# Two-layer relational graph convolution with residuals and layer normalisation

A Trainium2 kernel in raw Bass, and a series of changes to it. Each change is traced through the code, then its result is given.

For each layer the tensor engine multiplies node features by the relation weights, the scalar engine copies the products from PSUM into staging buffers, and DMAs store them in `products`. The pool engine gathers the product rows of each tile of 128 edges into a ring of 100 slots. The scalar engine weighs them, the tensor engine scatters them through one-hot matmuls into windows of 128 nodes, and the vector engine adds each step into `aggT`. While the first layer is still being summed, slots interleaved with the batches turn finished windows into second-layer features, products and root terms through three buffers of `hnew` and `slot_stage`; unused slots point at dummy windows past the real ones. Counting semaphores between the engines order all of this, and `link` makes the vector engine wait for its own instruction.

## The inputs

The reference program's inputs, by name, type and shape:

~~~text
x: float32 [12500, 128]
src: int32 [200000]
dst: int32 [200000]
edge_type_8: int32 [200000]
L0_gnn_basis: float32 [2, 8, 128, 128]
L0_gnn_comp: float32 [2, 8, 8]
L0_gnn_root: float32 [2, 128, 128]
L0_gnn_bias: float32 [2, 128]
~~~

## The kernel

This version passes the check below. Parts that the changes do not touch are left out, as marked.

~~~python
import numpy as np
import concourse.bass as bass
from concourse import mybir
from concourse.alu_op_type import AluOpType as ALU
from contextlib import ExitStack
F32 = mybir.dt.float32
I32 = mybir.dt.int32
BF16 = mybir.dt.bfloat16
ACT = mybir.ActivationFunctionType
P = 128
EPS = 1e-5
COUNT_BITS = 4095
TRUE_BY_SCHEDULE = "the schedule on the chip takes them from counts of tiles and windows, bounded by the shapes"
def build(nc, x, srcT, src_tail, etT, et_tail, dst_ends, dst, et, basis, comp, root, bias, out):
    N, H = x.shape
    E = dst.shape[0]
    LAYERS, RELS, BASES = comp.shape
    R = 128
    TILES = -(-E // R)
    FULL = E // R
    TAIL = E - FULL * R
    assert TAIL
    WIN = P
    WINDOWS = -(-N // WIN)
    BATCH = 8
    BATCHES = -(-(TILES + WINDOWS - 1) // BATCH)
    GROUPS = -(-BATCHES * BATCH // P)
    RING = 100
    HALF = RING // 2
    FLIGHT = 10
    GROUP = 5
    LAG = RING - FLIGHT
    ROUNDS = TILES // RING
    REST = TILES - ROUNDS * RING
    assert REST and ROUNDS >= 4 and HALF % FLIGHT == 0
    ROWS = 125
    COLS = E // ROWS
    assert ROWS * COLS == E
    TROWS = -(-TILES // P)
    TLAST = TILES - (TROWS - 1) * P
    CH = 512
    CHUNKS = -(-N // CH)
    SPAN = 2
    assert SPAN * P >= P + WINDOWS
    BIG = 100000.0
    assert max(TILES, GROUPS * P) <= COUNT_BITS
    NODE_TILES = -(-N // P)
    STAGES = 6
    UNROLL = 6
    SLOT_BUFS = 3
    SPARSE = 192
    DENSE = 2
    assert SPARSE % UNROLL == 0 and UNROLL // 2 == SLOT_BUFS and SPARSE < BATCHES
    slot_batch = [b for b in range(1, SPARSE, 2)] + [b for b in range(SPARSE, BATCHES) for _ in range(DENSE)]
    IN_LOOP = len(slot_batch)
    DUMMY = WINDOWS
    COMPLETE_AT_LEAST = [min(WINDOWS, max(0, b * BATCH - (TILES - 1))) for b in slot_batch]
    SLOTS = max([WINDOWS] + [i + 1 + WINDOWS - c for i, c in enumerate(COMPLETE_AT_LEAST)])
    assert SLOTS > IN_LOOP and BATCHES * BATCH - (TILES - 1) >= WINDOWS
    NODES = (WINDOWS + SLOT_BUFS) * WIN
    def width(c):
        return min(CH, N - c * CH)
    def parts(c):
        return [(k, min(P, width(c) - k)) for k in range(0, width(c), P)]
    def pieces(c):
        whole = width(c) // P * P
        return [q for q in ((0, P, whole), (whole, width(c) - whole, H)) if q[1] and q[2]]
    keys = nc.dram_tensor("keys", (TILES, R), F32).ap()
    counts = nc.dram_tensor("counts", (TILES, R), F32).ap()
    products = [nc.dram_tensor(f"products{n}", ((N, NODES)[n] * RELS, H), F32).ap() for n in range(LAYERS)]
    slot_col = nc.dram_tensor("slot_col", (SLOTS + 1, 1), I32).ap()
    idxT = nc.dram_tensor("idxT", (R, TILES), I32).ap()
    step_tile = nc.dram_tensor("step_tile", (GROUPS * P, 2), I32).ap()
    step_col = nc.dram_tensor("step_col", (GROUPS * P, 1), I32).ap()
    OFF0 = 13
    tile_step = nc.dram_tensor("tile_step", (16 + TROWS * P, 1), I32).ap()
    with ExitStack() as ctx:
        def sb(name, shape, dt=F32):
            return ctx.enter_context(nc.sbuf_tensor(name, shape, dt))
        def sem(name):
            return ctx.enter_context(nc.semaphore(name))
# ... lines 82 to 87 left out
        W = sb("W", [P, LAYERS, RELS * H])
        onehot = sb("onehot", [P, 2 * BATCH, P])
        S = sb("S", [P, 2, BATCH * P])
# ... lines 91 to 119 left out
        NB = 8
# ... lines 121 to 124 left out
        bank = [ctx.enter_context(nc.psum_tensor(f"bank{i}", [P, 512], F32)) for i in range(8)]
        PB = 2
# ... lines 127 to 129 left out
        def carve(n):
            nonlocal a
            v = aggT[0:ROWS, a:a + n]
            a += n
            return v
# ... lines 135 to 214 left out
        def move_rows(eng, dram, sbuf, c, to_dram, done):
            whole = width(c) // P * P
            for lo, n, w in ((0, P, whole), (whole, width(c) - whole, width(c) - whole)):
                if w:
                    d = dram[c * CH + lo:c * CH + lo + w, :].rearrange("(t p) f -> p t f", p=n)
                    s = sbuf[0:n, lo:lo + w // n * H].rearrange("p (t f) -> p t f", f=H)
                    eng.dma_start(*((d, s) if to_dram else (s, d))).then_inc(done, 16)
        def store_rows(eng, dram, sbuf, c, done):
            move_rows(eng, dram, sbuf, c, True, done)
        def moves(c):
            return (width(c) >= P) + (width(c) % P > 0)
        def stores(k, upto=CHUNKS):
            return sum(moves(c) for c in range(k, upto, 4))
        def over_batches(eng, body, slots_of=None):
            for b in range(UNROLL):
                body(b, b, b >= 2)
                if slots_of and b % 2:
                    slots_of(b, b // 2, 1)
            turns = (SPARSE if slots_of else BATCHES) // UNROLL
            with eng.Fori(1, turns) as i:
                for u in range(UNROLL):
                    body(i * UNROLL + u, u, True)
                    if slots_of and u % 2:
                        slots_of(i * UNROLL + u, i * SLOT_BUFS + u // 2, 1, (u // 2, i))
            for b in range(turns * UNROLL, BATCHES):
                body(b, b % UNROLL, True)
                if slots_of:
                    slots_of(b, slot_batch.index(b), DENSE)
        def last_slots(slots_of):
            for j in range(IN_LOOP, SLOTS, BATCH):
                slots_of(BATCHES, j, min(BATCH, SLOTS - j))
        def buffer_of(j, known):
            return known or (j % SLOT_BUFS, j // SLOT_BUFS)
        def slot_columns(engine, j, n):
            _, cols = nc.values_load_multi_w_load_instructions(
                slot_col[bass.ds(j, n), :].rearrange("s a -> a s"), engines=[engine],
                min_val=0, max_val=(DUMMY + SLOT_BUFS - 1) * WIN, skip_runtime_bounds_check_because=TRUE_BY_SCHEDULE)
            return cols
        def by_pool(L, c):
            return L.n == 1 and c % 2 == 1
        def nodes(c):
            return slice(c * CH, c * CH + width(c))
        def wait_made(eng, L, c):
            pool = sum(by_pool(L, k) for k in range(c + 1))
            if pool:
                eng.wait_ge(L.made_pool, pool)
            eng.wait_ge(L.made, c + 1 - pool)
        def tile_nodes_of(i):
            return slice(i * P, min(N, i * P + P))
        def stored_count(q):
            return len(range(q, NODE_TILES, STAGES))
        def tiles_of(c):
            return range(c * (CH // P), min(NODE_TILES, (c + 1) * (CH // P)))
        T_BANKS = (4, 5, 6, 7)
        LEAD = 8
        PER_CHUNK = RELS * BASES // LEAD
# ... lines 271 to 283 left out
        def factors(dve, v, c, link):
            q, m = c % NB, len(parts(c))
            dve.wait_ge(var_ready, c + 1)
            dve.wait_ge(std_ready, c + 1)
            link(v.reciprocal(rstd[:, q, 1, 0:m], rstd[:, q, 0, 0:m]))
            v.scalar_tensor_tensor(rstd[:, q, 2, 0:m], moments[:, q, 0:m, 0], -1.0, rstd[:, q, 1, 0:m],
                                   ALU.mult, ALU.mult).then_inc(ln_ready, 1)
        block = ctx.enter_context(nc.Block())
        @block.gpsimd
        def _(pool):
# ... lines 294 to 304 left out
            with nc.allow_non_contiguous_dma(reason="tables by step"):
                g.dma_start(tile_step[OFF0:OFF0 + TROWS * P, :].rearrange("(t j) a -> t (j a)", j=P), sched_i[:]
                            ).then_inc(tables_out, 16)
                g.dma_start(step_tile.rearrange("(g p) c -> p g c", p=P), stile[:]).then_inc(tables_out, 16)
                g.dma_start(step_col.rearrange("(g p) a -> p (g a)", p=P), scol[:]).then_inc(tables_out, 16)
                pool.wait_ge(tables_out, 48)
                g.dma_start(complete_i[:, 0:SPARSE // 2],
                            step_col.rearrange("(b s) a -> a b s", s=2 * BATCH)[:, 0:SPARSE // 2, BATCH]).then_inc(cols_in, 16)
                g.dma_start(complete_i[:, SPARSE // 2:SPARSE // 2 + BATCHES - SPARSE],
                            step_col.rearrange("(b s) a -> a b s", s=BATCH)[:, SPARSE:BATCHES, 0]).then_inc(cols_in, 16)
            pool.wait_ge(pairs_ready, 1)
            for half, (of_tiles, of_edges) in enumerate(((keys, key), (counts, count))):
                flat = of_tiles.rearrange("t k -> (t k)")
                g.dma_start(flat[0:E].rearrange("(p c) -> p c", p=ROWS), of_edges).then_inc(pairs_out, 16)
                g.dma_start(flat[E:].rearrange("(a c) -> a c", a=1), pad_row[:, half, :]).then_inc(pairs_out, 16)
            pool.wait_ge(pairs_out, 64)
            for k in range(GROUPS):
                if k >= 2:
                    pool.wait_ge(pair_got[k % 2], 32 * (k // 2))
                for half, of_tiles in enumerate((keys, counts)):
                    g.indirect_dma_start(out=pair_in[:, k, half], out_offset=None, in_=of_tiles,
                                         in_offset=bass.IndirectOffsetOnAxis(ap=idxg[:, k:k + 1], axis=0)
                                         ).then_inc(pair_got[k % 2], 16)
            pool.wait_ge(slots_ready, 1)
            g.dma_start(slot_col.rearrange("(a j) c -> a (j c)", a=1), slot_i).then_inc(slots_out, 16)
            def gather(L, slot, index):
                g.indirect_dma_start(out=ring[0:R, slot * P:(slot + 1) * P], out_offset=None, in_=products[L.n],
                                     in_offset=bass.IndirectOffsetOnAxis(ap=index, axis=0)
                                     ).then_inc(L.got[slot // GROUP % (FLIGHT // GROUP)], 16)
            def turn(L, t):
                for slot in range(RING):
                    if slot % HALF == 0:
                        pool.wait_ge(L.idx_in[slot // HALF], 16 * (t + 1))
                        pool.nop(nofuse=True)
                    if slot % GROUP:
                        pass
                    elif isinstance(t, int) and t == 0:
                        if slot >= FLIGHT:
                            pool.wait_ge(L.landed, slot + GROUP - FLIGHT)
                    else:
                        pool.wait_ge(L.landed, t * RING + (slot + GROUP - FLIGHT))
                        pool.nop(nofuse=True)
                    gather(L, slot, idx[0:R, slot // HALF, slot % HALF:slot % HALF + 1])
            for L in layers:
                if L.n == 0:
                    pool.wait_ge(slots_out, 16)
                    for q in range(STAGES):
                        pool.wait_ge(L.stored[q], 16 * stored_count(q))
                else:
                    pool.wait_ge(layers[0].weighted, BATCHES * BATCH)
                    _, needed = nc.values_load_multi_w_load_instructions(
                        slot_col[SLOTS:SLOTS + 1, :].rearrange("s a -> a s"), engines=[mybir.EngineType.Pool],
                        min_val=1, max_val=SLOTS, skip_runtime_bounds_check_because=TRUE_BY_SCHEDULE)
                    pool.wait_ge(slot_landed, needed[0] & COUNT_BITS)
                    pool.nop(nofuse=True)
                turn(L, 0)
                with pool.Fori(1, ROUNDS) as t:
                    turn(L, t)
                pool.wait_ge(rest_in, 16)
                for slot in range(REST):
                    if slot % GROUP == 0:
                        pool.wait_ge(L.landed, ROUNDS * RING + slot + GROUP - FLIGHT)
                    gather(L, slot, idx_rest[0:R, slot:slot + 1])
            L = layers[1]
            pool.wait_ge(L.added, BATCHES * BATCH)
            mine_c = [c for c in range(CHUNKS) if by_pool(L, c)]
            for i in range(len(mine_c) + 1):
                if i < len(mine_c):
                    w = nodes(mine_c[i])
                    g.tensor_scalar(aggT[:, w], aggT[:, w], 0.0, None, ALU.max).then_inc(L.relu_made, 1)
                if i:
                    w = nodes(mine_c[i - 1])
                    pool.wait_ge(L.relu_made, i)
                    g.tensor_tensor(hT[:, w], hT[:, w], aggT[:, w], ALU.add).then_inc(L.made_pool, 1)
        @block.sync
        def _(sp):
            def load_idx(L, chunk, k):
                sp.dma_start(idx[0:R, k], idxT[:, bass.ds(chunk * HALF, HALF)]).then_inc(L.idx_in[k], 16)
# ... lines 383 to 391 left out
            with nc.allow_non_contiguous_dma(reason="one element of each tile of edges"):
# ... lines 393 to 396 left out
                sp.dma_start(tile_nodes[TROWS - 1:TROWS, 0, TLAST - 1:TLAST],
                             dst[(TILES - 1) * R:(TILES - 1) * R + 1].rearrange("(a b) -> a b", a=1)).then_inc(tiles_in, 16)
            def ends_at(k, first, rows, cols, to):
                sp.dma_start(to, dst_ends[k, first:first + rows * cols].rearrange("(t j) -> t j", j=cols)).then_inc(tiles_in, 16)
            t = TROWS - 1
            ends_at(0, 0, t, P, tile_nodes[0:t, 0, :])
# ... lines 403 to 406 left out
            sp.dma_start(basis_sb[:, 1], basis[1].rearrange("b i o -> i b o")).then_inc(weights_in, 16)
            sp.dma_start(rootW[:], root.rearrange("l i o -> i l o")).then_inc(weights_in, 16)
            with nc.allow_non_contiguous_dma(reason="bias by feature"):
                sp.dma_start(biasT[:], bias.rearrange("l o -> o l")).then_inc(weights_in, 16)
# ... lines 411 to 413 left out
            sp.dma_start(idx_rest[0:R, :], idxT[:, ROUNDS * RING:TILES]).then_inc(rest_in, 16)
            def store_products(L):
                for i in range(NODE_TILES):
                    w = tile_nodes_of(i)
                    sp.wait_ge(L.staged, 2 * i + 2)
                    sp.dma_start(products[L.n].rearrange("(n r) f -> n (r f)", r=RELS)[w, :],
                                 stage[0:w.stop - w.start, i % STAGES, :]).then_inc(L.stored[i % STAGES], 16)
            def pass_on(L, i, n, free, landings):
                if free:
# ... lines 423 to 426 left out
                for k in range(0, n, GROUP):
                    of = min(GROUP, n - k)
                    if free:
                        sp.wait_ge(L.weighted, done[k // GROUP] & COUNT_BITS)
                        sp.nop(nofuse=True)
                    sp.wait_ge(L.got[k // GROUP], landings * GROUP - 16 * (GROUP - of))
                    sp.sem_inc(L.landed, of)
            def turn(L, t, reload=(True, True), first=False):
                for half in range(2):
                    for k in range(HALF // FLIGHT):
                        at = half * HALF + k * FLIGHT
                        landings = 16 * (t * (RING // FLIGHT) + (at // FLIGHT + 1))
                        if first and at == LAG:
                            sp.wait_ge(tables_out, 48)
                        pass_on(L, t * RING + at, FLIGHT, not first or at >= LAG, landings)
                    if reload[half]:
                        load_idx(L, 2 * t + 2 + half, half)
            for L in layers:
                if L.n == 0:
                    store_products(L)
                turn(L, 0, first=True)
                with sp.Fori(1, ROUNDS - 1) as t:
                    turn(L, t)
                turn(L, ROUNDS - 1, reload=(False, False))
                for i in range(0, REST, FLIGHT):
                    pass_on(L, ROUNDS * RING + i, min(FLIGHT, REST - i), True, 16 * ((ROUNDS * RING + i) // FLIGHT + 1))
                if L.n == 0:
                    load_idx(layers[1], 0, 0)
                    load_idx(layers[1], 1, 1)
# ... lines 456 to 461 left out
        def _(act):
            s = nc.scalar
            act.dma_start(compB[:], comp.rearrange("l r b -> (l r b)").rearrange("(a n) -> a n", a=1)
                          .to_broadcast([P, LAYERS * RELS * BASES])).then_inc(comp_in, 16)
            for c in range(4):
                move_rows(act, x, x_in[:, c], c, False, x_loaded[c])
            def scale_diag(n):
                if n == 0:
                    act.wait_ge(comp_in, 16)
                    act.wait_ge(const_done, 1)
                if n >= 8:
                    act.wait_ge(diag_used, n - 7)
                s.activation(diag[:, n % 8], ident[:], ACT.Copy, scale=compB[:, n:n + 1]).then_inc(diag_made, 1)
            def keep_w(q):
                act.wait_ge(w_summed, q + 1)
                s.activation(W[:, q // 2, q % 2 * 512:(q % 2 + 1) * 512], bank[4 + q % 2][:], ACT.Copy).then_inc(w_kept, 1)
            def keep_x(c):
                act.wait_ge(x_turned, c + 1)
                s.activation(hT[:, c * CH:c * CH + width(c)], bank[c % 2][:, 0:width(c)], ACT.Copy).then_inc(x_kept, 1)
                if c + 4 < CHUNKS:
                    move_rows(act, x, x_in[:, c % 4], c + 4, False, x_loaded[c % 4])
            def keep_product(L, i):
                n = tile_nodes_of(i).stop - i * P
                if i >= STAGES:
                    act.wait_ge(L.stored[i % STAGES], 16 * (i // STAGES))
                for half in range(2):
                    j = 2 * i + half
                    act.wait_ge(L.multiplied, j + 1)
                    s.activation(stage[0:n, i % STAGES, half * 512:(half + 1) * 512],
                                 bank[T_BANKS[j % len(T_BANKS)]][0:n, :], ACT.Copy).then_inc(L.staged, 1)
            def start_agg(L, c):
                act.wait_ge(L.root_made, c + 1)
                s.activation(aggT[:, c * CH:c * CH + width(c)], bank[c % 2][:, 0:width(c)], ACT.Identity,
                             bias=biasT[:, L.n:L.n + 1]).then_inc(L.agg_ready, 1)
            for c in range(LEAD):
                for n in range(c * PER_CHUNK, (c + 1) * PER_CHUNK):
# ... lines 498 to 512 left out
            for k in range(GROUPS):
                act.wait_ge(table_turned, k + 1)
                s.activation(relnorm[0:R, :, k * P:(k + 1) * P], bank[6 + k % 2][0:R, 0:2 * P].rearrange("p (t s) -> p t s", t=2),
                             ACT.Copy).then_inc(table_kept, 1)
            for c in range(CHUNKS):
                start_agg(layers[0], c)
            def weigh_batch(L, b, u, late):
                _, v = nc.values_load_multi_w_load_instructions(
                    step_tile[bass.ds(b * BATCH, BATCH), :].rearrange("(a s) c -> a (s c)", a=1),
                    engines=[mybir.EngineType.Activation], min_val=0, max_val=(RING - 1) * P,
                    skip_runtime_bounds_check_because=TRUE_BY_SCHEDULE)
                for k in range(BATCH):
                    if k % 4 == 0:
                        act.wait_ge(L.landed, v[2 * (k + 3)] & COUNT_BITS)
                        act.nop(nofuse=True)
                        if late:
                            act.wait_ge(L.scattered, 2 * (b - 2) + k // 4 + 1)
                    s.activation(rows[0:R, u % 2 * BATCH + k, :], ring[0:R, bass.ds(v[2 * k + 1], P)], ACT.Copy,
                                 scale=relnorm[0:R, 1, bass.ds(b * BATCH + k, 1)]).then_inc(L.weighted, 1)
            def keep_slots(b, first, n, known=None):
                L = layers[1]
                cols = slot_columns(mybir.EngineType.Activation, first, n)
                for k in range(n):
                    j, (q, turn) = first + k, buffer_of(first + k, known)
                    if known or j >= SLOT_BUFS:
                        act.wait_ge(L.stored[q], turn * 16)
                        act.sem_inc(slot_landed, 1)
                    for half in range(2):
                        act.wait_ge(L.multiplied, j * 2 + half + 1)
                        s.activation(slot_stage[q][:, half * 512:(half + 1) * 512], bank[4 + half][:], ACT.Copy
                                     ).then_inc(L.staged, 1)
                    act.wait_ge(L.root_made, j + 1)
                    s.activation(aggT[:, bass.ds(cols[k], WIN)], bank[6][:, 0:WIN], ACT.Identity,
                                 bias=biasT[:, L.n:L.n + 1]).then_inc(L.agg_ready, 1)
                    act.wait_ge(L.staged, j * 2 + 2)
                    act.dma_start(products[1].rearrange("(n r) f -> n (r f)", r=RELS)[bass.ds(cols[k], WIN), :],
                                  slot_stage[q]).then_inc(L.stored[q], 16)
            act.wait_ge(tables_out, 48)
            act.wait_ge(slots_out, 16)
            over_batches(act, lambda b, u, late: weigh_batch(layers[0], b, u, late), keep_slots)
            last_slots(keep_slots)
            for j in range(SLOTS, SLOTS + SLOT_BUFS):
                act.wait_ge(layers[1].stored[j % SLOT_BUFS], 16 * (j // SLOT_BUFS))
                act.sem_inc(slot_landed, 1)
            over_batches(act, lambda b, u, late: weigh_batch(layers[1], b, u, late))
            act.wait_ge(layers[1].scattered, 2 * BATCHES)
            for c in range(4):
                move_rows(act, x, final_x[:, c], c, False, x_again[c])
            def deviation(c):
                q, m = c % NB, len(parts(c))
                act.wait_ge(var_ready, c + 1)
                s.activation(rstd[:, q, 0, 0:m], moments[:, q, 0:m, 1], ACT.Sqrt, bias=epsc[:]).then_inc(std_ready, 1)
                if c + 4 < CHUNKS:
                    move_rows(act, x, final_x[:, c % 4], c + 4, False, x_again[c % 4])
            def normalise(c):
                q, o = c % NB, c % 4
                act.wait_ge(ln_ready, c + 1)
                if c >= 4:
                    act.wait_ge(out_done[o], 16 * stores(o, c))
                for i, (k, n) in enumerate(parts(c)):
                    last = s.activation(rows_out[0:n, o, k:k + H], bank[q][0:n, k:k + H], ACT.Identity,
                                        bias=rstd[0:n, q, 2, i:i + 1], scale=rstd[0:n, q, 1, i:i + 1])
                last.then_inc(ln_done, 1)
# ... lines 576 to 581 left out
        def _(pe):
            t = nc.tensor
            pe.wait_ge(const_done, 1)
            def turn_x(c):
                pe.wait_ge(x_loaded[c % 4], 16 * stores(c % 4, c + 1))
                if c >= 2:
                    pe.wait_ge(x_kept, c - 1)
                for k, n in parts(c):
                    last = t.transpose(bank[c % 2][:, k:k + n], x_in[0:n, c % 4, k:k + H], ident[0:n, 0:n])
                last.then_inc(x_turned, 1)
# ... lines 592 to 604 left out
            def multiply(L, i):
                w, banks = tile_nodes_of(i), T_BANKS
                for half in range(2):
                    j = 2 * i + half
                    if j >= len(banks):
                        pe.wait_ge(L.staged, j - len(banks) + 1)
                    t.matmul(bank[banks[j % len(banks)]][0:w.stop - w.start, :], hT[:, w],
                             W[:, L.n, half * 512:(half + 1) * 512], start=True, stop=True).then_inc(L.multiplied, 1)
            def root_product(L, c):
                if c >= 2:
                    pe.wait_ge(L.agg_ready, c - 1)
                t.matmul(bank[c % 2][:, 0:width(c)], rootW[:, L.n, :], hT[:, c * CH:c * CH + width(c)],
                         start=True, stop=True).then_inc(L.root_made, 1)
            def turn_bounds():
                pe.wait_ge(bounds_to_pe, 1)
                for k in range(4):
                    last = t.transpose(bank[2][0:RELS, k * P:k * P + ROWS], bounds[0:ROWS, k * RELS:(k + 1) * RELS],
                                       ident[0:ROWS, 0:ROWS])
                last.then_inc(bounds_from_pe, 1)
            def sum_carry():
                pe.wait_ge(to_pe, 1)
                t.matmul(carry_psum, before[:], sched[:, 1, P - 1:P], start=True, stop=True).then_inc(from_pe, 1)
            def turn_runs():
                pe.wait_ge(bounds_to_pe, 2)
                for k in range(2):
                    last = t.transpose(bank[2][0:ROWS, k * RELS:(k + 1) * RELS], runT[:, k, 0:ROWS], ident[0:RELS, 0:RELS])
                last.then_inc(bounds_from_pe, 1)
            def turn_schedule():
                pe.wait_ge(to_pe, 2)
                t.transpose(turned_psum[:, 0:TROWS], sched[:, 2, :], ident[0:TROWS, 0:TROWS])
                t.transpose(turned_psum[:, TROWS:2 * TROWS], sched[:, 0, :], ident[0:TROWS, 0:TROWS]).then_inc(from_pe, 1)
            def count_masks():
                pe.wait_ge(mask_made, TROWS)
                for k in range(GROUPS):
                    for i in range(min(k + 1, TROWS)):
                        m = mask[:, i, (k - i) * P:(k - i + 1) * P] if k - i < SPAN else ones_bf
                        last = t.matmul(bank[3][:, 3 * k:3 * k + 3], m, one_dd[:, i, :], start=(i == 0),
                                        stop=(i == min(k, TROWS - 1)))
                last.then_inc(mask_used, 1)
# ... lines 644 to 657 left out
            for c in range(LEAD):
                turn_x(c + 1)
                for n in range(c * PER_CHUNK, (c + 1) * PER_CHUNK):
                    w_product(n)
            pe.wait_ge(w_kept, 2)
            for c in range(LEAD, CHUNKS):
                if c > LEAD:
                    turn_x(c)
                pe.wait_ge(x_kept, c - LEAD + 1)
                multiply_first(c - LEAD)
            pe.wait_ge(x_kept, CHUNKS)
            for c in range(CHUNKS - LEAD, CHUNKS):
                multiply_first(c)
            L = layers[0]
            pe.wait_ge(L.staged, 2 * NODE_TILES)
            for n in range(RELS * BASES, LAYERS * RELS * BASES):
                w_product(n)
            for k in range(GROUPS):
                pe.wait_ge(rel_made, k + 1)
                if k >= 2:
                    pe.wait_ge(table_kept, k - 1)
                t.transpose(bank[6 + k % 2][0:R, 0:P], pair_in[:, k, 0], ident[:])
                t.transpose(bank[6 + k % 2][0:R, P:2 * P], pair_in[:, k, 1], ident[:]).then_inc(table_turned, 1)
            for c in range(CHUNKS):
                root_product(L, c)
            def scatter(L, b, u):
                if not isinstance(b, int) or b >= PB:
                    pe.wait_ge(L.added, (b - PB + 1) * BATCH)
                for k in range(BATCH):
                    if k % 4 == 0:
                        pe.wait_ge(L.weighted, b * BATCH + k + 4)
                        pe.wait_ge(L.onehots, 2 * b + k // 4 + 1)
                    at = u % 2 * BATCH + k
                    last = t.matmul(bank[2 * (u % PB) + k // 4][:, k % 4 * P:(k % 4 + 1) * P], rows[0:R, at, :],
                                    onehot[0:R, at, :], start=True, stop=True)
                    if k % 4 == 3:
                        last.then_inc(L.scattered, 1)
            def multiply_slots(b, first, n, known=None):
                L = layers[1]
                for k in range(n):
                    j, (q, turn) = first + k, buffer_of(first + k, known)
                    late = known or j >= 1
                    pe.wait_ge(h_made, j + 1)
                    for half in range(2):
                        if late:
                            pe.wait_ge(L.staged, j * 2 - 1 + half)
                        t.matmul(bank[4 + half][:], hnew[:, q], W[:, 1, half * 512:(half + 1) * 512],
                                 start=True, stop=True).then_inc(L.multiplied, 1)
                    if late:
                        pe.wait_ge(L.agg_ready, j)
                    t.matmul(bank[6][:, 0:WIN], rootW[:, 1, :], hnew[:, q], start=True, stop=True).then_inc(L.root_made, 1)
            pe.wait_ge(layers[0].agg_ready, CHUNKS)
            pe.wait_ge(w_kept, 2 * LAYERS)
            pe.wait_ge(table_kept, GROUPS)
            over_batches(pe, lambda b, u, late: scatter(layers[0], b, u), multiply_slots)
            last_slots(multiply_slots)
            pe.wait_ge(layers[0].added, BATCHES * BATCH)
            over_batches(pe, lambda b, u, late: scatter(layers[1], b, u))
            for c in range(CHUNKS):
                wait_made(pe, layers[1], c)
                pe.wait_ge(x_again[c % 4], 16 * stores(c % 4, c + 1))
                if c >= NB:
                    pe.wait_ge(ln_done, c - NB + 1)
                for k, n in parts(c):
                    t.matmul(bank[c % NB][0:n, k:k + H], hT[:, c * CH + k:c * CH + k + n], ident[:], start=True, stop=False)
                    last = t.matmul(bank[c % NB][0:n, k:k + H], ident[0:n, 0:n], final_x[0:n, c % 4, k:k + H],
                                    start=False, stop=True)
                last.then_inc(v_made, 1)
        @block.vector
        def _(dve):
            v = nc.vector
            chain = [0]
            def link(ins):
                chain[0] += 1
                ins.then_inc(dve_step, 1)
                dve.wait_ge(dve_step, chain[0])
            v.memset(src_all[:, FULL:TILES], 0)
            link(v.memset(et_all[:, FULL:TILES], 0))
            dve.sem_inc(cleared, 1)
            v.memset(tile_nodes, 0)
            v.memset(dst_i[:, 0:1], N + 1)
            link(v.memset(dst_i[:, COLS + 1:COLS + 2], N + 1))
            dve.sem_inc(cleared, 1)
            v.memset(pad_row[:, 0, :], -1.0)
            v.memset(pad_row[:, 1, :], 0.0)
            v.memset(epsc[:], EPS)
            v.memset(aggT[:, N:], 0.0)
            v.memset(hT[:, N:], 0.0)
            v.memset(runT, 0.0)
            dve.wait_ge(iota_done, 1)
            v.tensor_scalar(ident[:], iota[:, 0:P], part[:], None, ALU.is_equal)
            link(v.tensor_scalar(before[:], iota[0:TROWS, 0:TROWS], part[0:TROWS], None, ALU.is_gt))
            dve.sem_inc(const_done, 1)
            dve.wait_ge(turned_in, 64)
            link(v.scalar_tensor_tensor(src_all, src_all, float(RELS), et_all, ALU.mult, ALU.add))
            dve.sem_inc(idx_made, 1)
            dve.wait_ge(edges_in, 64)
# ... lines 755 to 802 left out
            for i in range(TROWS):
                w = min(SPAN, GROUPS - i) * P
                v.tensor_scalar(mask[:, i, 0:w], iota[:, 0:w], offT[:, i:i + 1], None, ALU.is_ge).then_inc(mask_made, 1)
            def count_pairs(r):
                link(v.tensor_scalar(mine, et_i, float(r), None, ALU.is_equal))
                link(v.tensor_tensor_scan(total, keep[:, 0:COLS], mine, init[0:ROWS, r:r + 1], ALU.mult, ALU.add))
                link(v.tensor_tensor_scan(total[:, ::-1], keep[:, 1:COLS + 1][:, ::-1], total[:, ::-1],
                                          init[0:ROWS, RELS + r:RELS + r + 1], ALU.mult, ALU.max))
                link(v.copy_predicated(count, mine.bitcast(mybir.dt.uint32), total))
            count_pairs(0)
            dve.wait_ge(mask_used, 1)
            link(v.tensor_copy(found[:], bank[3][:, 0:3 * GROUPS].rearrange("p (g c) -> p g c", c=3)))
            tile1 = found[:, :, 0]
            link(v.tensor_tensor(tmpg[:, 2, :], found[:, :, 1], found[:, :, 2], ALU.add))
            link(v.tensor_tensor(tmpg[:, 0, :], tmpg[:, 2, :], step_no[:], ALU.add))
            v.tensor_scalar(win128[:], tmpg[:, 0, :], float(P), None, ALU.mult)
            link(v.tensor_scalar(tmpg[:, 1, :], tmpg[:, 0, :], float(WINDOWS), float(SLOT_BUFS), ALU.is_ge, ALU.mult))
            link(v.scalar_tensor_tensor(tmpg[:, 1, :], tmpg[:, 0, :], float(WINDOWS), tmpg[:, 1, :], ALU.min, ALU.add))
            link(v.tensor_scalar(scol[:], tmpg[:, 1, :], float(WIN), None, ALU.mult))
            v.tensor_scalar(idxg[:], tile1, -1.0, None, ALU.add)
            v.tensor_copy(stile[:, :, 0], tile1)
            link(v.tensor_scalar(tmpg[:, 1, :], tile1, -1.0, None, ALU.add))
            for k in range(1, ROUNDS + 1):
                link(v.tensor_scalar(tmpg[:, 2, :], tile1, float(k * RING + 1), float(RING), ALU.is_ge, ALU.mult))
                link(v.tensor_tensor(tmpg[:, 1, :], tmpg[:, 1, :], tmpg[:, 2, :], ALU.subtract))
            link(v.tensor_scalar(stile[:, :, 1], tmpg[:, 1, :], float(P), None, ALU.mult))
            dve.sem_inc(sched_ready, 1)
            for r in range(1, RELS):
# ... lines 831 to 856 left out
            for k in range(GROUPS):
# ... lines 858 to 860 left out
                v.reciprocal(pair_in[:, k, 1], pair_in[:, k, 1]).then_inc(rel_made, 1)
            dve.wait_ge(table_kept, GROUPS)
            dve.wait_ge(tables_out, 48)
            dve.wait_ge(slots_out, 16)
            dve.wait_ge(w_kept, 2 * LAYERS)
            link(v.tensor_copy(seg_psum, seg_order[:]))
            def four_steps(L, b, u, half, late):
                if late:
                    dve.wait_ge(L.scattered, 2 * (b - 2) + half + 1)
                at = u % 2 * BATCH + half * 4
                keys = relnorm[0:R, 0, bass.ds(b * BATCH + half * 4, 4)].unsqueeze(2).to_broadcast([R, 4, P])
                v.tensor_tensor(onehot[0:R, at:at + 4, :], seg_psum[0:R].unsqueeze(1).to_broadcast([R, 4, P]), keys,
                                ALU.is_equal).then_inc(L.onehots, 1)
            def add_step(L, b, u, k, col, first):
                if k % 4 == 0:
                    dve.wait_ge(L.scattered, 2 * b + k // 4 + 1)
                if not first:
                    dve.wait_ge(L.added, b * BATCH + k)
                to = aggT[:, bass.ds(col, WIN)]
                v.tensor_tensor(to, to, bank[2 * (u % PB) + k // 4][:, k % 4 * P:(k % 4 + 1) * P],
                                ALU.add).then_inc(L.added, 1)
            def columns(b):
                _, cols = nc.values_load_multi_w_load_instructions(
                    step_col[bass.ds(b * BATCH, BATCH), :].rearrange("s a -> a s"), engines=[mybir.EngineType.DVE],
                    min_val=0, max_val=NODES, skip_runtime_bounds_check_because=TRUE_BY_SCHEDULE)
                return cols
            def new_nodes(b, first, n, known=None):
                cols = slot_columns(mybir.EngineType.DVE, first, n)
                dve.wait_ge(layers[0].added, b * BATCH)
                for k in range(n):
                    j, (q, turn) = first + k, buffer_of(first + k, known)
                    if known or j >= SLOT_BUFS:
                        dve.wait_ge(layers[1].agg_ready, j - (SLOT_BUFS - 1))
                    w = bass.ds(cols[k], WIN)
                    v.scalar_tensor_tensor(hnew[:, q], aggT[:, w], 0.0, hT[:, w], ALU.max, ALU.add)
                    v.scalar_tensor_tensor(hT[:, w], aggT[:, w], 0.0, hT[:, w], ALU.max, ALU.add).then_inc(h_made, 1)
            AFTER = 1
            for L in layers:
                def body(b, u, late):
                    adding = not isinstance(b, int) or b >= AFTER
                    if isinstance(b, int) and b == AFTER:
                        dve.wait_ge(L.agg_ready, CHUNKS if L.n == 0 else SLOTS)
                    if adding:
                        cols = columns(b - AFTER)
                    for k in range(BATCH):
                        if k % 4 == 0:
                            four_steps(L, b, u, k // 4, late)
                        if adding:
                            add_step(L, b - AFTER, (u - AFTER) % UNROLL, k, cols[k],
                                     isinstance(b, int) and b == AFTER and k == 0)
                over_batches(dve, body, new_nodes if L.n == 0 else None)
                for b in range(BATCHES - AFTER, BATCHES):
                    cols = columns(b)
                    for k in range(BATCH):
                        add_step(L, b, b % UNROLL, k, cols[k], False)
                dve.wait_ge(L.added, BATCHES * BATCH)
                if L.n == 0:
                    last_slots(new_nodes)
            L = layers[1]
            for c in range(CHUNKS + 4):
                if c < CHUNKS and not by_pool(L, c):
                    w = nodes(c)
                    v.scalar_tensor_tensor(hT[:, w], aggT[:, w], 0.0, hT[:, w], ALU.max, ALU.add).then_inc(L.made, 1)
                if 2 <= c < CHUNKS + 2:
                    variance(dve, v, c - 2, link)
                if c >= 4:
                    factors(dve, v, c - 4, link)
def kernel(x, src, dst, edge_type_8, L0_gnn_basis, L0_gnn_comp, L0_gnn_root, L0_gnn_bias):
# ... lines 929 to 946 left out
    args = [nc.dram_tensor(k, a.shape, mybir.dt.from_np(a.dtype), kind="ExternalInput").ap() for k, a in arrays.items()]
    out = nc.dram_tensor("out", arrays["x"].shape, F32, kind="ExternalOutput").ap()
# ... lines 949 to 952 left out
~~~

## The check

Each version is built for the chip and then run in the instruction-level simulator with its race detector on. The run must end, and the outputs must be finite and agree with the reference within bounds. A version can fail by a data race (a PSUM bank conflict among them), a semaphore race, a deadlock, NaN or inf, wrong values, a read of memory that it has not written, or a refusal by the build. The simulator fills memory that was never written with NaN and refuses most reads of bytes that still belong to an earlier tile.

## Change 1, to the kernel above

~~~diff
--- before.py
+++ after.py
@@ -235,7 +235,7 @@
                 for u in range(UNROLL):
                     body(i * UNROLL + u, u, True)
                     if slots_of and u % 2:
-                        slots_of(i * UNROLL + u, i * SLOT_BUFS + u // 2, 1, (u // 2, i))
+                        slots_of(i * UNROLL + u, i * SLOT_BUFS + u // 2, 1, u // 2)
             for b in range(turns * UNROLL, BATCHES):
                 body(b, b % UNROLL, True)
                 if slots_of:
@@ -244,7 +244,7 @@
             for j in range(IN_LOOP, SLOTS, BATCH):
                 slots_of(BATCHES, j, min(BATCH, SLOTS - j))
         def buffer_of(j, known):
-            return known or (j % SLOT_BUFS, j // SLOT_BUFS)
+            return j % SLOT_BUFS if isinstance(j, int) else known
         def slot_columns(engine, j, n):
             _, cols = nc.values_load_multi_w_load_instructions(
                 slot_col[bass.ds(j, n), :].rearrange("s a -> a s"), engines=[engine],
@@ -533,9 +533,9 @@
                 L = layers[1]
                 cols = slot_columns(mybir.EngineType.Activation, first, n)
                 for k in range(n):
-                    j, (q, turn) = first + k, buffer_of(first + k, known)
-                    if known or j >= SLOT_BUFS:
-                        act.wait_ge(L.stored[q], turn * 16)
+                    j, q = first + k, buffer_of(first + k, known)
+                    if not isinstance(j, int) or j >= SLOT_BUFS:
+                        act.wait_ge(L.stored[q], (j - q) // SLOT_BUFS * 16)
                         act.sem_inc(slot_landed, 1)
                     for half in range(2):
                         act.wait_ge(L.multiplied, j * 2 + half + 1)
@@ -692,11 +692,11 @@
                                     onehot[0:R, at, :], start=True, stop=True)
                     if k % 4 == 3:
                         last.then_inc(L.scattered, 1)
-            def multiply_slots(b, first, n, known=None):
+            def multiply_slots(b, first, n, known=0):
                 L = layers[1]
                 for k in range(n):
-                    j, (q, turn) = first + k, buffer_of(first + k, known)
-                    late = known or j >= 1
+                    j, q = first + k, buffer_of(first + k, known)
+                    late = not isinstance(j, int) or j >= 1
                     pe.wait_ge(h_made, j + 1)
                     for half in range(2):
                         if late:
@@ -884,12 +884,12 @@
                     step_col[bass.ds(b * BATCH, BATCH), :].rearrange("s a -> a s"), engines=[mybir.EngineType.DVE],
                     min_val=0, max_val=NODES, skip_runtime_bounds_check_because=TRUE_BY_SCHEDULE)
                 return cols
-            def new_nodes(b, first, n, known=None):
+            def new_nodes(b, first, n, known=0):
                 cols = slot_columns(mybir.EngineType.DVE, first, n)
                 dve.wait_ge(layers[0].added, b * BATCH)
                 for k in range(n):
-                    j, (q, turn) = first + k, buffer_of(first + k, known)
-                    if known or j >= SLOT_BUFS:
+                    j, q = first + k, buffer_of(first + k, known)
+                    if not isinstance(j, int) or j >= SLOT_BUFS:
                         dve.wait_ge(layers[1].agg_ready, j - (SLOT_BUFS - 1))
                     w = bass.ds(cols[k], WIN)
                     v.scalar_tensor_tensor(hnew[:, q], aggT[:, w], 0.0, hT[:, w], ALU.max, ALU.add)
~~~

The change passes only the buffer number `u // 2` to the slot functions, has `buffer_of` use it when `j` is not an integer, and computes the turn in `keep_slots` from `j` and `q`. Two things are to be checked: whether `(j - q) // SLOT_BUFS * 16` equals the stores already made from `slot_stage[q]`, and whether every looped slot, buffer 0 included, still takes its reuse waits.

In the loop of `over_batches`, `i` runs from 1 to 31 because `SPARSE // UNROLL` is 32. Slot `j` is `i * SLOT_BUFS + u // 2` with `u` equal to 1, 3 or 5, so `q` is 0, 1 or 2 and `j - q` is `3 * i`. The wait is therefore for `16 * i`. The opening batches made slots 0, 1 and 2, one store of 16 per buffer, and each earlier trip added one more, which makes `i` stores from `slot_stage[q]`. Integer slots start again at 96: there `q` is 0 and the wait is 512, the 32 stores of slots 0, 3, up to 93.

Buffer 0 is now passed as a 0, which is false, but no test reads its truth. A looped `j` is built from the loop value `i` and is not an `int`. So `keep_slots` takes its `stored` wait and `slot_landed` increment, `multiply_slots` sets `late`, and `new_nodes` awaits `agg_ready` of `j - 2`, which follows the root matmul of slot `j - 3`, the last reader of that `hnew[:, q]`. Integer slots 0 to 2 use fresh buffers, and `buffer_of` ignores `known` for them. Every reuse is ordered.

Verdict: it passes the check.

Result: the version passed the check.

## Change 2, to the kernel above

~~~diff
--- before.py
+++ after.py
@@ -346,17 +346,8 @@
                         pool.nop(nofuse=True)
                     gather(L, slot, idx[0:R, slot // HALF, slot % HALF:slot % HALF + 1])
             for L in layers:
-                if L.n == 0:
-                    pool.wait_ge(slots_out, 16)
-                    for q in range(STAGES):
-                        pool.wait_ge(L.stored[q], 16 * stored_count(q))
-                else:
-                    pool.wait_ge(layers[0].weighted, BATCHES * BATCH)
-                    _, needed = nc.values_load_multi_w_load_instructions(
-                        slot_col[SLOTS:SLOTS + 1, :].rearrange("s a -> a s"), engines=[mybir.EngineType.Pool],
-                        min_val=1, max_val=SLOTS, skip_runtime_bounds_check_because=TRUE_BY_SCHEDULE)
-                    pool.wait_ge(slot_landed, needed[0] & COUNT_BITS)
-                    pool.nop(nofuse=True)
+                for q in range(STAGES):
+                    pool.wait_ge(L.stored[q], 16 * stored_count(q))
                 turn(L, 0)
                 with pool.Fori(1, ROUNDS) as t:
                     turn(L, t)
@@ -442,8 +433,7 @@
                     if reload[half]:
                         load_idx(L, 2 * t + 2 + half, half)
             for L in layers:
-                if L.n == 0:
-                    store_products(L)
+                store_products(L)
                 turn(L, 0, first=True)
                 with sp.Fori(1, ROUNDS - 1) as t:
                     turn(L, t)
~~~

The change makes the sync engine run `store_products` for both layers and makes the pool engine wait on `L.stored` before both layers' gathers, dropping its `slot_landed` wait. Two things are to be checked: whether `stage` holds the second layer's products when `store_products` sends it to `products[1]`, and whether each count of `L.stored[q]` that `keep_slots` awaits stands for a store from `slot_stage[q]`.

`store_products` waits for `L.staged` of `2 * i + 2` and then sends `stage[..., i % STAGES, :]`. For `layers[1]`, `keep_slots` raises `staged` twice per slot with activations that write `slot_stage[q]`, so the slots up to `i` meet that wait without any write of `stage`. `stage` was filled by `keep_product` for the first layer's stores. The bytes sent to `products[1]` are thus not what the count announces. That is a second fault.

`keep_slots` stores `slot_stage[q]` with `then_inc(L.stored[q], 16)` and awaits `turn * 16` on the same semaphore before rewriting the buffer. The sync engine now also adds 16 to `L.stored[i % STAGES]`, so tiles 0, 6, 12 and on feed `stored[0]`. It starts as soon as its last `sem_inc(L.landed, of)` of the first layer and two index loads are issued. The scalar engine must still weigh those last tiles and run `last_slots`, which is not empty because `SLOTS > IN_LOOP`. For tile 0 the sync engine's wait for `staged` of 2 does not put its store after the `stored` waits of the last slots, so either engine's store can satisfy those. This is a semaphore race on `layers[1].stored[0]`, and a slot buffer may be rewritten while its DMA still reads it.

Verdict: it fails with a semaphore race.

Result: the version failed with a semaphore race.

~~~text
SemaphoreRace: SP (I-2955) increments semaphore 186:stored0_1 from 576 to 592 and is not ordered after Activation (I-6806)'s wait for it >= 544, which can be met by Activation (I-6592) (incremented it to 544) and also by this update: on hardware the wait may pass after either.
~~~

## Change 3, to the kernel above

~~~diff
--- before.py
+++ after.py
@@ -228,8 +228,8 @@
         def over_batches(eng, body, slots_of=None):
             for b in range(UNROLL):
                 body(b, b, b >= 2)
-                if slots_of and b % 2:
-                    slots_of(b, b // 2, 1)
+                if slots_of and b == UNROLL - 1:
+                    slots_of(b, 0, SLOT_BUFS)
             turns = (SPARSE if slots_of else BATCHES) // UNROLL
             with eng.Fori(1, turns) as i:
                 for u in range(UNROLL):
~~~

The change handles the first `SLOT_BUFS` slots together after the last batch of the opening `UNROLL`, instead of one after each odd batch. Two things are to be checked: whether the windows of these slots are complete in `aggT` when `new_nodes` reads them, and whether the waits on `h_made`, `multiplied`, `staged` and `agg_ready` can all be met with three slots in a row.

Slots 0, 1 and 2 belong to batches 1, 3 and 5, and `complete_i` takes their window state from `step_col` at steps 8, 24 and 40. `new_nodes` is now called with `b` equal to 5 and waits for `layers[0].added` of 40, which covers all three. By then `body(5)` has issued the adds of batch 4, so the vector engine itself brings the count to 40. Those adds need `scattered` up to 10, from `scatter` of batch 4. A window complete after 8 or 24 steps is still complete after 40.

`new_nodes` has no reuse wait for `j` below 3; it fills `hnew` buffers 0, 1 and 2 and brings `h_made` to 3. The tensor engine's slot 0 needs only `h_made`, slot 1 needs `staged` 1 and 2 and `agg_ready` 1, and slot 2 needs `staged` 3 and 4 and `agg_ready` 2. The scalar engine's slot `k` needs `multiplied` 2k+1 and 2k+2 and `root_made` k+1. Each wait points at an earlier slot or an earlier stage of the same slot, so no circle forms. `scatter` of batch 5 needs `weighted` 48, `onehots` 12 and `added` 32, all issued before the slots. Looped slot 3 then finds `staged` reaching 6 and `agg_ready` 3.

Verdict: it passes the check.

Result: the version passed the check.
